# A change to a kernel

A Trainium2 kernel in Tile. Each change is traced through the code before it is run; then its result is given, and at the end why.

## The inputs

From the reference program:

~~~python
kernel_name = 'mk_adaln_d2_jaxref_r8_4d150e'
~~~

The reference program's inputs, by name, type and shape:

~~~text
L0_attn_x: float32 [4, 1024, 128]
L0_attn_qkv_w: float32 [384, 128]
L0_attn_out_w: float32 [128, 128]
L0_attn_out_b: float32 [128]
L0_ffn_router_w: float32 [8, 128]
L0_ffn_expert_w1: float32 [8, 512, 128]
L0_ffn_expert_b1: float32 [8, 512]
L0_ffn_expert_w2: float32 [8, 128, 512]
L0_ffn_expert_b2: float32 [8, 128]
L0_c: float32 [4, 128]
L0_wmod: float32 [128, 768]
L1_attn_in_proj_w: float32 [384, 128]
L1_attn_in_proj_b: float32 [384]
L1_attn_out_proj_w: float32 [128, 128]
L1_attn_out_proj_b: float32 [128]
L1_attn_Qp_w: float32 [64, 128]
L1_attn_Qp_b: float32 [64]
L1_attn_Kp_w: float32 [64, 128]
L1_attn_Kp_b: float32 [64]
L1_attn_Vp_w: float32 [128, 128]
L1_attn_Vp_b: float32 [128]
L1_attn_lam: float32 []
L1_attn_ff1_w: float32 [512, 128]
L1_attn_ff1_b: float32 [512]
L1_attn_ff2_w: float32 [128, 512]
L1_attn_ff2_b: float32 [128]
L1_attn_ln1_g: float32 [128]
L1_attn_ln1_b: float32 [128]
L1_attn_ln2_g: float32 [128]
L1_attn_ln2_b: float32 [128]
L1_ffn_Wr: float32 [128, 8]
L1_ffn_W1: float32 [8, 128, 512]
L1_ffn_b1: float32 [8, 512]
L1_ffn_W2: float32 [8, 512, 128]
L1_ffn_b2: float32 [8, 128]
L1_c: float32 [4, 128]
L1_wmod: float32 [128, 768]
~~~

## The kernel

This version passes the check below. Parts that the changes do not touch are left out, as marked.

~~~python
import math
from contextlib import ExitStack, nullcontext
import concourse.bass as bass
import concourse.tile as tile
from concourse import mybir
from concourse.masks import make_causal_mask, make_identity, make_upper_triangular
from concourse._compat import with_exitstack
F32 = mybir.dt.float32
AF = mybir.ActivationFunctionType
ALU = mybir.AluOpType
AX = mybir.AxisListType
PSUM = bass.MemoryType.PSUM
P = 128
B, T, C = 4, 1024, 128
NT = T // P
NH = T // 512
E, FF, NK = 8, 512, 4
H, DH, R = 16, 8, 64
G = 4
KK = int(T * 0.2)
CAP = int(T / E * 1.25)
PLACES = (640, CAP)
RUNS = (((0, 3), (3, 2)), ((0, 2),))
DEEP = (P, CAP // 2)
FAR = 65536.0
EPS = 1e-5
MASKED = -3.0e38
KEY_MIN, KEY_PAD, KEY_CHOSEN = -88.0, -1000.0, -2000.0
SEEK, AIM, DEV = 5, KK - 8, 0.8532
MID = float(T - (AIM + KK))
WIDE, STAY = 0.5, 0.85
# ... lines 32 to 37 stand in the diff
    nc = tc.nc
    order = ExitStack()
    order.enter_context(tc.manual_schedule())
    const = ctx.enter_context(tc.tile_pool(name="const", bufs=1))
    small = ctx.enter_context(tc.tile_pool(name="small", bufs=2))
    fs_ctx, a0_ctx, f0_ctx = ExitStack(), ExitStack(), ExitStack()
    fs = fs_ctx.enter_context(tc.tile_pool(name="fs", bufs=1))
    a0 = a0_ctx.enter_context(tc.tile_pool(name="a0", bufs=2))
    psb = order.enter_context(tc.tile_pool(name="big", bufs=2, space=PSUM))
    ps = order.enter_context(tc.tile_pool(name="ps", bufs=3, space=PSUM))
    psa = order.enter_context(tc.tile_pool(name="av", bufs=1, space=PSUM))
    def load(name, shape, src, eng=nc.sync, pool=const, **kw):
        t = pool.tile(shape, F32, name=name, **kw)
        eng.dma_start(out=t, in_=src)
        return t
    def rows_from(src, n):
        return src.rearrange("(o r) c -> o r c", o=1).to_broadcast([P, n, C])
    x = const.tile([P, B, NT, C], F32, name="x")
    def load_x(b):
        for h in range(2):
            t0 = b * T + h * 512
# ... lines 59 to 71 left out
    rows = load("rows", [P, len(ROWS), C], rows_from(a["rows"], len(ROWS)))
    row = {n: rows[:, k, :] for k, n in enumerate(ROWS)}
# ... lines 74 to 76 left out
    wm.append(load("wm1", [P, 6 * C], a["wmod1"], nc.sync, a0, bufs=1))
    ident = const.tile([P, P], F32, name="ident")
    make_identity(nc, ident)
    mhalf = const.tile([P, NT], F32, name="mhalf")
    nc.gpsimd.memset(mhalf, -0.5)
    causal = a0.tile([P, P], F32, name="causal", bufs=1)
    make_causal_mask(nc, causal, mask_val=MASKED)
    zero = a0.tile([P, 256], F32, name="zero", bufs=1)
    nc.gpsimd.memset(zero, 0.0)
    earlier = const.tile([P, P], F32, name="earlier")
    make_upper_triangular(nc, earlier, diag=False)
    ones = const.tile([P, P], F32, name="ones")
    nc.gpsimd.memset(ones, 1.0)
    halves = const.tile([P, NT], F32, name="halves")
    nc.gpsimd.memset(halves, 0.5)
# ... lines 92 to 105 stand in the diff
        w2 = wpool.tile([P, E, NK, C], F32, tag="w2", name=f"w2_{l}")
        for e in range(E):
            if l == 0:
                nc.sync.dma_start(out=w1[:, e], in_=a["w1_0"][:, e])
# ... lines 110 to 118 left out
    in_w = const.tile([P, 3, H, DH], F32, name="in_w")
    in_b = const.tile([P, 2], F32, name="in_b")
    o_w = const.tile([P, C], F32, name="o_w")
# ... lines 122 to 125 left out
    for g in range(G):
        for j in range(4):
            to, at = slice((4 * g + j) * DH, (4 * g + j + 1) * DH), slice(32 * j, 32 * j + DH)
            nc.sync.dma_start(out=o_w[to, :], in_=a["o_w"][at, g, :])
            nc.sync.dma_start(out=in_b[to, :], in_=a["in_b"][at, :, g])
    b1 = [load(f"b1_{l}", [P, E * NK], a[f"b1_{l}"]) for l in range(2)]
    v_b = load(
        "v_b", [P, H, DH],
        a["v_b"].rearrange("o (n d) -> o n d", d=32)[:, :, :DH].to_broadcast([P, H, DH]),
    )
    o_b = load("o_b", [P, C], a["o_w"][DH : DH + 1, 0, :].to_broadcast([P, C]))
    two_w = const.tile([P, 2, 2, R], F32, name="two_w")
    two_b = const.tile([P, 2], F32, name="two_b")
# ... lines 139 to 143 left out
    vp_w = load("vp_w", [P, C], a["vp_w"])
    ff1_w = load("ff1_w", [P, FF], a["ff1_w"])
    ff1_b = load("ff1_b", [P, NK], a["ff1_b"])
    ff2_w = load("ff2_w", [P, NK, C], a["ff2_w"])
# ... lines 148 to 153 stand in the diff
    ninth = const.tile([P, 1], F32, name="ninth")
    sig = const.tile([P, 1], F32, name="sig")
    osig = const.tile([P, 1], F32, name="osig")
    hscale = 1.0 / math.sqrt(DH)
    plus = const.tile([P, 1], F32, name="plus")
    gram2 = const.tile([R, 2, R], F32, name="gram2")
    weigh = const.tile([P, 3], F32, name="weigh")
    def constants():
        for e in range(E):
            nc.gpsimd.memset(base[0][:, e : e + 1], float(e * PLACES[0] + 1))
        nc.gpsimd.memset(flags, 0.0)
        yield "G", ("G", 1.0)
        for e in range(E):
# ... lines 167 to 173 stand in the diff
        )
        nc.vector.tensor_scalar_mul(in_b[:, 0:1], in_b[:, 0:1], hscale)
        nc.vector.tensor_scalar(osig, sig, -1.0, 1.0, ALU.mult, ALU.add)
        nc.vector.tensor_scalar_mul(o_b, o_b, sig)
        yield "G!", ("D", 0.8)
        nc.gpsimd.memset(plus[:R], 1.0)
        nc.gpsimd.memset(plus[R:], 0.0)
        nc.gpsimd.memset(gram2, 0.0)
        nc.gpsimd.memset(weigh, 0.0)
        nc.gpsimd.memset(weigh[R:, 0:1], 1.0)
        yield "G", ("G", 0.8)
        nc.gpsimd.tensor_copy(
            in_w.rearrange("p s n d -> p (s n) d"),
            spread.rearrange("p s g (j d) -> p (s g j) d", d=32)[:, :, :DH],
        )
        yield "", ("G", 1.0)
    cols = [const.tile([P, 6, B], F32, name=f"cols{l}") for l in range(2)]
    ga0 = a0.tile([P, B, C], F32, name="ga0", bufs=1)
# ... lines 192 to 194 left out
    gate_b = [gb0, brow1[:, :, 1, :]]
    sc = const.tile([P, 2, B], F32, name="sc")
    def columns(l):
        pc = ps.tile([P, 6, B], F32, tag="ms", name=f"pc{l}")
# ... lines 199 to 212 left out
    def modulated(l):
        columns(l)
        yield "D", ("P", 1.9), ("D", 1.0)
        cl = cols[l]
        if l == 0:
            todo = [
                ([cl[:, k, b : b + 1] for b in range(B)], t)
                for k, t in ((2, ga0), (4, ffn0[:, :, 0]), (3, ffn0[:, :, 1]), (5, gb0))
            ]
        else:
            todo = [([cl[:, k, b : b + 1] for k in (2, 5, 0, 1)], brow1[:, b]) for b in range(B)]
        for k, (src, to) in enumerate(todo):
            wide_ = a0.tile([P, 4, P], F32, tag="wide_", name=f"wide{l}{k}", bufs=1)
            for i, c in enumerate(src):
                nc.vector.tensor_copy(wide_[:, i, :], c.to_broadcast([P, P]))
            yield "", ("D", 0.7)
            pr = ps.tile([P, 4, C], F32, tag="ms", name=f"prm{l}{k}")
            for i in range(4):
                nc.tensor.matmul(pr[:, i, :], lhsT=wide_[:, i, :], rhs=ident, start=True, stop=True)
            nc.scalar.copy(to, pr)
            yield "D", ("P", 1.1), ("A", 0.6)
            if l == 0 and k == 0:
                for b in range(B):
                    nc.vector.tensor_mul(vo_g[:, b, :], vo_w, ga0[:, b, :])
                    nc.vector.tensor_mul(gob[:, b, :], row["out_b"], ga0[:, b, :])
                yield "D", ("D", 2.8)
# ... lines 239 to 242 left out
    def normalized(dst, src, name):
        n = src.shape[1]
        st = small.tile([P, n, 6], F32, tag="ln_st", name=f"st_{name}", bufs=1)
# ... lines 246 to 263 left out
    def spend(*ops, after=None, shared=False, free=free, banks=banks):
        t = free["P"] if after is None else after
        last = ""
        for e, us in ops:
# ... lines 268 to 276 left out
            last = e
# ... lines 278 to 296 left out
    class Part:
# ... lines 298 to 312 left out
        def may(self, n):
# ... lines 314 to 365 left out
        while any(not p.over for p in parts):
# ... lines 367 to 374 left out
    def fours(h):
        return slice(4 * h, 4 * h + 4)
    def normal(dst, src, name, hs=(0, 1)):
        kind = name[:2].replace("0", "1")
        its = [4 * h + k for h in hs for k in range(4)]
        at = slice(its[0], its[-1] + 1)
# ... lines 381 to 401 left out
    def by_gpsimd(op, t, r, hs=(0, 1)):
        for h in hs:
            op(t[:, fours(h), :], t[:, fours(h), :], r(h))
    def rows_of(r, n=NT):
        return r.unsqueeze(1).to_broadcast([P, n, C])
    def transposed(dst, src, ps, name, scale=None, shift=None):
        for h in range(NH):
            pt = ps.tile([P, 4, P], F32, tag="ms", name=f"pt_{name}{h}")
# ... lines 410 to 418 left out
    def routed(l, b, hT, wgt, wgtT, pool, ps, places=None, hs=(0, 1)):
        n = 4 * len(hs)
        behind = l == 0 and b % 2 or hs == (1,)
        before_more = l == 0 and b % 2 == 0 or hs == (0,)
        pl = ps.tile([P, NT, E], F32, tag="ms", name=f"pl{l}{b}")
        pl = pl[:, :n]
        for i in range(n):
            t0 = (4 * hs[0] + i) * P
# ... lines 427 to 483 left out
            pp = ps.tile([P, NT, E], F32, tag="ms", name=f"pp{b}")[:, :n]
# ... lines 485 to 492 left out
        if places is not None:
            into, outof, both = places
            full = new("r_full", [P, NT, E])
            nc.vector.tensor_scalar(full, pp, PLACES[l] - 0.5, FAR, ALU.is_ge, ALU.mult)
            nc.vector.tensor_tensor(full, full, chosen, ALU.mult)
            nc.vector.tensor_tensor(
                lg, pp, base[l].unsqueeze(1).to_broadcast([P, n, E]), ALU.add
            )
            nc.vector.tensor_tensor(lg, lg, full, ALU.add)
            nc.vector.tensor_tensor(lg, lg, chosen, ALU.mult)
            yield "D", ("D", 1.5)
            at = new("r_at", [P, NT, 2])
            nc.vector.tensor_reduce(at[:, :, 0], lg, AX.X, ALU.max)
            nc.vector.tensor_reduce(at[:, :, 1], lg, AX.X, ALU.add)
            nc.vector.tensor_tensor(at[:, :, 1], at[:, :, 1], at[:, :, 0], ALU.subtract)
            nc.vector.tensor_tensor(lg, lg, wide(at[:, :, 0]), ALU.is_equal)
            nc.vector.tensor_tensor(lg, lg, wgt, ALU.mult)
            yield "D", ("D", 1.0)
            nc.vector.tensor_reduce(both[:, :, 0], lg, AX.X, ALU.add)
# ... lines 512 to 521 stand in the diff
        for h in range(NH):
            pw = ps.tile([P, 4, P], F32, tag="ms", name=f"pw{l}{b}{h}")
            for k in range(4):
                nc.tensor.transpose(pw[:E, k, :], wgt[:, 4 * h + k, :], ident)
# ... lines 526 to 529 left out
    def experts(l, w1, w2, act, run=""):
        with tc.tile_pool(name=f"ffn{l}{run}", bufs=2) as fp, tc.tile_pool(
            name=f"ffn_ps{l}{run}", bufs=2, space=PSUM
        ) as ps, tc.tile_pool(name=f"ffn_ps1{l}{run}", bufs=1, space=PSUM) as ps1:
            b2 = load(f"b2_{l}{run}", [E, C], a[f"b2_{l}"], nc.sync, fp, bufs=1)
            hTs, wgts, wgtTs = [], [], []
            for b in range(B):
                xn = fp.tile([P, NT, C], F32, tag="xn", name=f"xn{l}{b}")
                normalized(xn, x[:, b], f"f{l}{b}")
                hT = fp.tile([P, T], F32, tag="hT", bufs=B, name=f"hT{l}{b}")
# ... lines 540 to 563 left out
                py = ps.tile([P, 4, C], F32, tag="py", name=f"py{l}{b}{h}{e}")
# ... lines 565 to 575 left out
            def begin(b, h):
                acc = fp.tile([P, 4, C], F32, tag="acc", name=f"acc{l}{b}{h}")
                pb = ps1.tile([P, 4, C], F32, tag="pb", name=f"pb{l}{b}{h}")
                for i in range(4):
                    t0 = (4 * h + i) * P
# ... lines 581 to 586 left out
            def end(b, h, acc):
                xs = x[:, b, 4 * h : 4 * h + 4, :]
                nc.gpsimd.tensor_mul(acc, acc, rows_of(gate_b[l][:, b, :], 4))
                nc.gpsimd.tensor_add(xs, xs, acc)
                if l == 1:
                    t0 = b * T + h * 512
                    nc.sync.dma_start(
                        out=out[t0 : t0 + 512].rearrange("(i p) c -> p i c", p=P), in_=xs
                    )
            pending = None
            for b in range(B):
                for h in range(NH):
                    acc = begin(b, h)
                    for e in range(E):
                        hid = up(b, h, e)
                        if pending is not None:
                            down(*pending[:5])
                            if pending[2] == E - 1:
                                end(pending[0], pending[1], pending[4])
                        pending = (b, h, e, hid, acc)
# ... lines 607 to 617 stand in the diff
                xh = xn[:, fours(h), :]
                nc.vector.tensor_tensor(xh, xh, rows_of(ffn0[:, b, 0, :], 4), ALU.mult)
                nc.vector.tensor_tensor(xh, xh, rows_of(ffn0[:, b, 1, :], 4), ALU.add)
                yield "D" if h == 0 else "", ("D", 1.4)
            if b:
                yield (lambda: b - 1 in queued), sends0[b - 1].finish
        hT = turn()
        for h in hs:
            pt = ps.tile([P, 4, P], F32, tag="ms", name=f"ptf{l}{b}{h}")
            for k in range(4):
                nc.tensor.transpose(pt[:, k, :], xn[:, 4 * h + k, :], ident)
            pt = pt.rearrange("p k t -> p (k t)")
            if l == 0:
                nc.scalar.copy(hT[:, half(h)], pt)
            else:
                nc.scalar.activation(
                    hT[:, half(h)], pt, AF.Identity,
                    bias=cols[l][:, 3, b : b + 1], scale=cols[l][:, 4, b : b + 1],
                )
            yield "!" if h != hs[-1] else "", ("P", 1.1), ("A", 0.7)
# ... lines 638 to 657 stand in the diff
                )
                tc.declare_no_dep(to.ins, group=f"sent{l}{q}", reason="places differ")
# ... lines 660 to 690 stand in the diff
            e, _, m = u
            if k0 == 0:
                hids[u] = fp.tile([P, NK, most * p], F32, tag="hid", name=f"hid{l}{q}")
            ph = psb.tile([P, 2, 512], F32, tag="big", name=f"ph{l}{q}")
            for k in range(k0, k0 + 2):
                nc.tensor.matmul(
                    ph[:, k - k0, : m * p], lhsT=w1[:, e, k * P : (k + 1) * P],
                    rhs=hss[u][:, : m * p], start=True, stop=True,
                )
            for k in range(k0, k0 + 2):
                nc.scalar.activation(
                    hids[u][:, k, : m * p], ph[:, k - k0, : m * p], act,
                    bias=b1[l][:, e * NK + k : e * NK + k + 1],
                )
        def down(u):
            e, _, m = u
            py = ps.tile([P, m, C], F32, tag="ms", name=f"py{l}{q}")
            for i in range(m):
                for k in range(NK):
                    nc.tensor.matmul(
                        py[:p, i, :], lhsT=hids[u][:, k, i * p : (i + 1) * p],
                        rhs=w2[:, e, k, :], start=(k == 0), stop=(k == NK - 1),
# ... lines 713 to 719 stand in the diff
        for i in range(len(units) + 2):
            if i < len(units):
                u = units[i]
                if i + 2 < len(units):
                    load(units[i + 2])
                pt, hs = shift(u)
                if l:
                    nc.vector.tensor_scalar(
# ... lines 728 to 733 stand in the diff
            if 1 <= i <= len(units):
                u = units[i - 1]
                for k0 in range(0, NK, 2):
                    up(u, k0)
                    us = u[2] * p / 512.0
                    yield "A!" if k0 == 0 else "!", ("P", 2.1 * us), ("A", 0.45 + 0.75 * us)
# ... lines 740 to 749 stand in the diff
                y_of[i] = ys(i)
                for k, y in enumerate(y_of[i]):
# ... lines 752 to 760 stand in the diff
            if i >= 2:
                j = i - 2
# ... lines 763 to 787 stand in the diff
    sg = small.tile([P, 2, B], F32, name="sg")
    nc.scalar.activation(sg, cT, AF.Sigmoid)
    nc.scalar.activation(sig, lam, AF.Sigmoid)
    nc.vector.tensor_mul(sc, sg, cT)
    fold = []
    for k in range(3):
        pt = ps.tile([P, P], F32, tag="ms", name=f"ptw{k}")
        nc.tensor.transpose(pt, qkv[:, k * C : (k + 1) * C], ident)
        fold.append(a0.tile([P, C], F32, name=f"fold{k}", bufs=1))
        nc.vector.tensor_copy(fold[k], pt)
    qk_w = a0.tile([P, C], F32, name="qk_w", bufs=1)
    vo_w = a0.tile([P, C], F32, name="vo_w", bufs=1)
    for lhs, rhs, dst, scale in (
        (fold[0], fold[1], qk_w, 1.0 / math.sqrt(C)), (fold[2], out_w, vo_w, 1.0)
    ):
        pq = ps.tile([P, C], F32, tag="ms", name="pfold")
# ... lines 804 to 808 left out
    def begin0(b):
        xn = a0.tile([P, NT, C], F32, name="xn", bufs=1)
        yield from normal(xn, x[:, b], "a0")
        hT = a0.tile([P, T], F32, name="hT")
        for h in range(NH):
            pt = ps.tile([P, 4, P], F32, tag="ms", name="pta0")
# ... lines 815 to 823 left out
            pq = ps.tile([P, 512], F32, tag="ms", name="pqa0")
# ... lines 825 to 828 left out
        for h in range(NH):
            pv = ps.tile([P, 4, C], F32, tag="ms", name="pva0")
            for k in range(4):
                t0 = (4 * h + k) * P
# ... lines 833 to 856 left out
    def turned0(b, qt, pr):
        prT = a0.tile([P, NT, P], F32, name="prT")
        for k0 in range(0, qt + 1, 4):
            k1 = min(qt + 1, k0 + 4)
            pt = ps.tile([P, 4, P], F32, tag="ms", name="pt0")
# ... lines 862 to 870 left out
    def attended0(b, qt, prT, z):
# ... lines 872 to 879 left out
        nc.vector.scalar_tensor_tensor(xt, pa, rz, xt, ALU.mult, ALU.add)
        spend(("P", (qt + 1) * 0.27), ("D", 0.6))
    before = tc.dram_tile([B, P, NT * C], F32, name="before")
    def sent0(b):
        nc.sync.dma_start(out=before[b], in_=x[:, b].rearrange("p i c -> p (i c)"))
        xn = fs.tile([P, NT, C], F32, tag="xns", name=f"xns{b}", bufs=2)
        def turn():
            return fs.tile([P, T], F32, tag="hTs", name=f"hTs{b}")
        yield from sent_out(0, b, xn, turn, fs)
    tiles = [(b, qt) for b in range(B) for qt in (0, 7, 1, 6, 2, 5, 3, 4)]
    first = Part(modulated(0))
    begins0 = [Part(begin0(b), 18.8, 8 * b - 6.0, 8 * b - 1.0) for b in range(B)]
    sends0 = [Part(sent0(b), 47.5, 8 * b + 9.1, 8 * b + 12.0) for b in range(B)]
# ... lines 893 to 899 stand in the diff
    for _ in range(2):
        begins0[0].go()
    first.finish()
    begins0[0].finish()
    scored, turns = {}, {}
    def slot(n):
        for _ in range(6):
            may = [p for p in beside if p.first <= n and p.fits(0.3 if p in begins0 else 1.0, 1.5)]
            most = max(may, key=lambda p: p.lag(n), default=None)
            if most is None or most.lag(n) <= 0.0:
                return
            most.go()
# ... lines 912 to 923 left out
    drain(beside[len(begins0) + len(sends0) :] + sends0[:2])
    works0 = [
        Part(worked_on(0, q, w1_0, w2_0, b2r0, AF.Gelu, f0), after=[sends0[2 * q + 1]])
# ... lines 927 to 931 left out
    def attention(general):
        with tc.tile_pool(name=f"a1{general}", bufs=1) as ap, ExitStack() as wp_ctx:
# ... lines 934 to 944 left out
            st = {}
            def turned(dst, src, hs=(0, 1)):
                for h in hs:
                    pt = ps.tile([P, 4, P], F32, tag="ms", name="pt1")
# ... lines 949 to 952 left out
            last = None if general else B - 1
# ... lines 954 to 962 left out
                    pq = ps.tile([P, 512], F32, tag="ms", name="pqg")
# ... lines 964 to 980 left out
            def project(b, u):
                yield until(begins[b], "near", b)
                if u >= 2:
                    assert ("qk", u - 1) in st[b]
                g = u % 4
                if b == last:
                    qg, kg, cs = qgs[u % 2], kgs[(0, 2, 1)[u % 3]], half(u // 4)
                else:
                    qg, kg, cs = qgs[u % 2], kgs[u % 2], slice(0, T)
                for s, to, cs in ((1, kg, slice(0, T)), (0, qg, cs)):
                    for j in range(4):
                        n = (4 * g + j) * DH
                        nc.sync.dma_start(
                            out=to[32 * j : 32 * j + DH, cs], in_=qk[b][s, n : n + DH, cs]
                        )
                st[b]["qk", u] = qg, kg
                yield "", ("-", 4.0)
            def begin(b):
# ... lines 999 to 1005 stand in the diff
                    yield "", ("G", 2.5)
                hT = o["hT"] = ap.tile([P, T], F32, tag="hT1", name="hT1")
                yield from turned(hT, h_)
                for h in range(NH):
                    pv = ps.tile([P, 4, C], F32, tag="ms", name="pvh")
                    for k in range(4):
                        t0 = (4 * h + k) * P
                        nc.tensor.matmul(
                            pv[:, k, :], lhsT=hT[:, t0 : t0 + P], rhs=in_w[:, 2].rearrange("p n d -> p (n d)"), start=True, stop=True
                        )
                    pv = pv.rearrange("p k (n d) -> p k n d", d=DH)
                    vb = v_b.unsqueeze(1)
                    if h == 0:
                        nc.vector.tensor_tensor(
                            v_first[b % 2][:, :, :DH], pv[:, 0], v_b, ALU.add
# ... lines 1021 to 1038 left out
                        pq = ps.tile([P, 512], F32, tag="ms", name="pq1")
# ... lines 1040 to 1047 left out
                for h in range(NH):
                    pv = ps.tile([P, 4, C], F32, tag="ms", name="pv1")
                    for k in range(4):
                        t0 = (4 * h + k) * P
# ... lines 1052 to 1067 left out
                pn = ps.tile([P, NT, R], F32, tag="ms", name="pkn")
# ... lines 1069 to 1079 left out
                pg = ps.tile([R, R + 1], F32, tag="ms", name="pg")
# ... lines 1081 to 1091 left out
                    pu = ps.tile([P, 512], F32, tag="ms", name="pu")
# ... lines 1093 to 1100 left out
                pe = ps.tile([P, NT, 3], F32, tag="ms", name="pe")
# ... lines 1102 to 1142 left out
            def ended(b, qt, ex, z):
                if "sp" not in st[b] and (b or not general):
                    yield over(ends[b - 1] if b else gets0[-1])
                if "sp" not in st[b]:
                    st[b]["sp"] = ap.tile([P, NT, C], F32, tag="sp", name="sp")
                exT = wp.tile([P, NT, P], F32, name="exT", bufs=1)
                for h in range(NH):
                    pt = ps.tile([P, 4, P], F32, tag="ms", name="ptk")
# ... lines 1151 to 1155 left out
                po = ps.tile([P, C + 1], F32, tag="ms", name="po1")
# ... lines 1157 to 1313 left out
                pt = ps.tile([P, 4, P], F32, tag="ms", name="ptm")
# ... lines 1315 to 1324 left out
            def maxima(b, g, h):
# ... lines 1326 to 1329 left out
                for q in range(4):
                    t0 = (4 * h + q) * P
# ... lines 1332 to 1349 left out
                pw = ps.tile([P, 512], F32, tag="ms", name="pw")
# ... lines 1351 to 1355 left out
            def values(b, g, h, k, part):
# ... lines 1357 to 1363 left out
                for j in range(4):
                    if k:
                        v = v_more[b % 2][:, k - 1, 4 * g + j, :]
                        to = pav[32 * j : 32 * j + DH + 1, cs]
                    else:
                        v = v_first[b % 2][:, 4 * g + j, :]
                        to = pav[32 * j : 32 * j + 32, cs]
                    nc.tensor.matmul(
                        to, lhsT=v, rhs=pr[:, j, cs], start=(k == 0),
# ... lines 1373 to 1380 left out
            def divided(b, g, h, raw):
                if (g, h) == (0, 0):
                    st[b]["cn"] = ap.tile([P, NT, G, 4, DH], F32, tag="cn", name="cn")
                pr = ps.tile([P, 4, P], F32, tag="ms", name="pr")
# ... lines 1385 to 1394 left out
            def end(b, hs=(0, 1)):
                o = st[b]
                h_, sp = o["h_"], o["sp"]
# ... lines 1398 to 1405 left out
                for h in hs:
                    pdn = ps.tile([P, 4, C], F32, tag="ms", name="pdn")
                    for k in range(4):
                        t0 = (4 * h + k) * P
# ... lines 1410 to 1425 left out
                for q in range(2 * hs[0], 2 * hs[-1] + 2):
                    hid = ap.tile([P, NK, 256], F32, name="hid1")
                    for k0 in range(0, NK, 2):
                        ph = ps.tile([P, 2, 256], F32, tag="ms", name="ph1")
# ... lines 1430 to 1440 left out
                    pf = ps.tile([P, 2, C], F32, tag="ms", name="pf")
# ... lines 1442 to 1448 left out
                    nc.vector.tensor_tensor(xs, pf, xs, ALU.add)
                    yield "!" if q < 2 * hs[-1] + 1 else "D", ("P", 1.8), ("D", 0.45)
                yield from normal(sp, x1, f"l2{b}", hs)
                for t in (row["ln2_g"], row["ln2_b"], brow1[:, b, 0, :]):
                    op = nc.gpsimd.tensor_add if t is row["ln2_b"] else nc.gpsimd.tensor_mul
                    by_gpsimd(op, sp, lambda _: rows_of(t, 4), hs)
                    yield "", ("G", 1.25 * len(hs))
                by_gpsimd(nc.gpsimd.tensor_add, x[:, b], lambda h: sp[:, fours(h), :], hs)
                yield "", ("G", 1.25 * len(hs))
            units = [(b, g, h) for b in range(B) for g in range(G) for h in range(NH)]
            if last:
                units[8 * last :] = [(last, g, h) for h in range(NH) for g in range(G)]
            steps = [(*u, k) for u in units for k in range(NT)]
            per = len(steps) // B
            begins, ends, projects, tops, sends = {}, {}, {}, {}, {}
# ... lines 1464 to 1470 stand in the diff
                yield from sends_of(b, (h,))
            for b in range(B):
                n = b * per
                begins[b] = Part(begin(b), 49.0, n - 45, n - 18)
                for g in range(G):
# ... lines 1476 to 1493 stand in the diff
                elif b < B -  1:
                    parts = [
                        Part(looked(b, 0), 106.0, n - 2, n + 51),
                        Part(looked(b, 1), 106.0, n + 20, n + 62),
# ... lines 1498 to 1505 stand in the diff
                    if b == last:
                        ends[b, f].after = [part]
            sides = [*begins.values(), *projects.values(), *tops.values(), *ends.values()]
# ... lines 1509 to 1512 left out
            def between(n):
                for _ in range(10):
                    may = [p for p in urgent + sides if p.may(n)]
                    now = outlook()
                    worth, best = max(((p.worth(n, now), -i) for i, p in enumerate(may)), default=(0, 0))
                    if worth <= 0.0:
                        return
                    best = may[-best]
                    best.go()
# ... lines 1522 to 1533 left out
            with tc.manual_schedule() if general else nullcontext():
                if general:
                    begins[0].finish()
                else:
                    ys = ap.tile([P, NT, C], F32, tag="sp", name="ys0")
# ... lines 1539 to 1545 stand in the diff
                        begins[b].after = [gets0[b]]
                    sides += gets0[2:]
                    early = Part(prologue(), after=[begins[0], projects[0, 0]])
                    projects[0, 0].after = [begins[0]]
# ... lines 1550 to 1558 left out
                for n, (b, g, h, k) in enumerate(steps):
# ... lines 1560 to 1562 left out
                    for j0 in (0, 2):
# ... lines 1564 to 1569 left out
                        if n % per == 0 and n and j0:
# ... lines 1571 to 1573 left out
                        if b == last and n % per == per // 2 and j0:
# ... lines 1575 to 1578 left out
                for f in range(len(parts)):
                    tops[B - 1, f].finish()
                finish(urgent)
                wp_ctx.close()
# ... lines 1583 to 1597 stand in the diff
            nc.sync.dma_start(out=x[:, b].rearrange("p i c -> p (i c)"), in_=before[b])
        with tc.tile_pool(name="w0g", bufs=1) as wpool:
            w1, w2 = expert_weights(0, wpool)
            experts(0, w1, w2, AF.Gelu, "g")
        with tc.tile_pool(name="bigg", bufs=2, space=PSUM) as psb, tc.tile_pool(
            name="psg", bufs=3, space=PSUM
        ) as ps, tc.tile_pool(name="avg", bufs=1, space=PSUM) as psa:
            attention(1)
        with tc.tile_pool(name="w1g", bufs=1) as wpool:
            w1, w2 = expert_weights(1, wpool)
            experts(1, w1, w2, AF.Relu, "g")
def _laid_out(i):
    import numpy as np
    f = {k: np.asarray(v) for k, v in i.items()}
    def heads(w):
        w = w.reshape(G, 4, DH, *w.shape[1:])
        p = np.zeros((G, 4, 32, *w.shape[3:]), w.dtype)
# ... lines 1615 to 1675 left out
~~~

## The check

Each version is built for the chip and then run in the instruction-level simulator with its race detector on. The run must end, and the outputs must be finite and agree with the reference within bounds. A version can fail by a data race, a semaphore race, a deadlock, NaN or inf, wrong values, a read of memory that it has not written, or a refusal by the build. The simulator fills memory that was never written with NaN and refuses most reads of bytes that still belong to an earlier tile. Tile gives a tile its slot at its first write; tiles of one tag take their slots in the order in which the code first writes them, while other ready work may be reordered; a deadlock over slots is found when the kernel is built. The race detector takes semaphore waits and drains, with what follows from them, as order. Queue order serves between TensorE's matmuls and transposes, except in the row-tile case below; on another engine it does not order a compute instruction's write after an earlier compute instruction's read, whatever the distance. It also counts as data races, when nothing orders them, two engines on one PSUM bank and 32-partition quadrant, reads included; two matmuls from different row tiles of one tiling mode into one bank and quadrant; and two Pool instructions in which different Q7 cores both read or both write the same 16 partitions, the cores being counted from each operand's start partition. A wait on an engine's compute instruction covers its earlier compute instructions. Most reads of SBUF or PSUM bytes last written under another tensor's name are refused, padding included.

## Change 1, to the kernel above

~~~diff
--- before.py
+++ after.py
@@ -32,6 +32,7 @@
 GROUPS, SOON, EARLY_P, EARLY, AHEAD = 3, 0.5, -0.3, -0.1, 0.03
 LOST, LATE = 0.2, 0.5
 TAX_A, TAX_D = (0.4, 3), (1.5, 2)
+LAST = (16, 16, 32, 1, 33, 14, 60, 34, 47, 60)
 ROWS = ["out_b", "vp_b", "ff2_b", "ln1_g", "ln1_b", "ln2_g", "ln2_b"]
 @with_exitstack
 def kernel_body(ctx: ExitStack, tc: tile.TileContext, a: dict, out: bass.AP):
@@ -92,14 +93,21 @@
     sent, done = [], []
     for l, n in enumerate(PLACES):
         of = range(B if l else B // 2)
-        sent.append([tc.dram_tile([E * n, C], F32, name=f"sent{l}{b}") for b in of])
-        done.append([tc.dram_tile([E * n, C], F32, name=f"done{l}{b}") for b in of])
+        sent.append([tc.dram_tile([E * n, C + l], F32, name=f"sent{l}{b}") for b in of])
+        done.append([tc.dram_tile([2 * T if l else E * n, C], F32, name=f"done{l}{b}") for b in of])
+    nowhere = a0.tile([P, 2, C + 1], F32, name="nowhere", bufs=1)
+    nc.gpsimd.memset(nowhere, 0.0)
+    nc.gpsimd.memset(nowhere[:, :, C:], FAR)
+    def fill(t, with_):
+        w = t.shape[0] // (2 * P)
+        nc.sync.dma_start(
+            out=t.rearrange("(p n r) c -> p n (r c)", p=P, n=w),
+            in_=with_.unsqueeze(1).to_broadcast([P, w, 2 * t.shape[1]]),
+        )
     def empty(l, b):
-        n = E * PLACES[l] * C // (P * 256)
-        nc.sync.dma_start(
-            out=sent[l][b].rearrange("(p n r) c -> p n (r c)", p=P, n=n),
-            in_=zero.unsqueeze(1).to_broadcast([P, n, 256]),
-        )
+        fill(sent[l][b], nowhere.rearrange("p r c -> p (r c)") if l else zero)
+        if l:
+            fill(done[l][b], zero)
     empty(0, 0)
     def expert_weights(l, wpool):
         w1 = wpool.tile([P, E, FF], F32, tag="w1", name=f"w1_{l}")
@@ -148,6 +156,8 @@
     for b in range(B):
         empty(1, b)
     place = const.tile([P, 4, 8], F32, name="place")
+    whole = a0.tile([P, NT], mybir.dt.int32, name="whole", bufs=1)
+    goes = const.tile([P, 2, NT], F32, name="goes")
     base = [const.tile([P, E], F32, name=f"base{l}") for l in range(2)]
     flags = const.tile([P, 2, B, NT], F32, name="flags")
     qk = [tc.dram_tile([2, P, T], F32, name=f"qk{b}") for b in range(B)]
@@ -167,7 +177,11 @@
             nc.gpsimd.memset(base[1][:, e : e + 1], float(e * PLACES[1] + 1))
         for k in range(8):
             nc.gpsimd.memset(place[:, :, k : k + 1], float(k))
-        yield "", ("G", 1.5)
+        nc.gpsimd.iota(whole, pattern=[[P, NT]], base=0, channel_multiplier=1)
+        yield "D", ("G", 1.8)
+        nc.vector.tensor_copy(goes[:, 0], whole)
+        nc.vector.tensor_scalar_add(goes[:, 1], goes[:, 0], float(T))
+        yield "", ("D", 0.4)
     def more_constants():
         nc.vector.tensor_reduce(
             ninth, ident.rearrange("p (j d) -> p j d", d=32)[:, :, DH], AX.X, ALU.add
@@ -512,10 +526,10 @@
             nc.vector.tensor_reduce(both[:, :, 1], wgt, AX.X, ALU.add)
             nc.vector.tensor_tensor(both[:, :, 1], both[:, :, 1], both[:, :, 0], ALU.subtract)
             nc.vector.tensor_scalar(into, at, 1.0, None, ALU.subtract)
-            nc.vector.tensor_scalar(
-                outof, at, float(E * PLACES[l]), 1.0, ALU.min, ALU.subtract
-            )
             if l == 0:
+                nc.vector.tensor_scalar(
+                    outof, at, float(E * PLACES[l]), 1.0, ALU.min, ALU.subtract
+                )
                 nc.vector.tensor_reduce(flags[:, 1, b, :], full, AX.X, ALU.max)
             yield "", ("D", 1.0)
             return
@@ -607,11 +621,13 @@
             down(*pending)
             end(pending[0], pending[1], pending[4])
     told = {}
+    done_by = {}
     sent_by = {}
     queued = set()
     def of(l, b):
         return b if l else b // 2
     def sent_out(l, b, xn, turn, fp, hs=(0, 1)):
+        xn_full, xn = xn, xn[:, :, :C]
         yield from normal(xn, x[:, b], f"f{l}", hs)
         if l == 0:
             for h in range(NH):
@@ -638,20 +654,27 @@
         wgt = fp.tile([P, NT, E], F32, tag="wgt", name=f"wgt{l}{b}")
         into = fp.tile([P, NT, 2], mybir.dt.int32, tag="into", name=f"into{l}{b}", bufs=2)
         if (l, b) not in told:
-            outof = const.tile([P, NT, 2], mybir.dt.int32, name=f"outof{l}{b}")
+            outof = None if l else const.tile([P, NT, 2], mybir.dt.int32, name=f"outof{l}{b}")
             told[l, b] = outof, const.tile([P, NT, 2], F32, name=f"both{l}{b}")
         its = slice(4 * hs[0], 4 * hs[-1] + 4)
-        there = [t[:, its] for t in (into, *told[l, b])]
+        there = [t and t[:, its] for t in (into, *told[l, b])]
         yield from routed(l, b, hT, wgt[:, its], None, fp, ps, there, hs)
         if l == 0:
             queued.add(b)
         q = of(l, b)
-        for i in range(its.start, its.stop):
-            for k in range(2):
+        if l == 0:
+            turns_ = [[(i, k) for k in range(2)] for i in range(NT)]
+        else:
+            pairs = range(its.start, its.stop, 2)
+            turns_ = [[(i, k), (i + 1, k)] for k in range(2) for i in pairs]
+        for turn_ in turns_:
+            for i, k in turn_:
+                if l and i == its.start:
+                    nc.gpsimd.tensor_copy(xn_full[:, its, C], goes[:, k, its])
                 to = nc.gpsimd.indirect_dma_start(
                     out=sent[l][q][:],
                     out_offset=bass.IndirectOffsetOnAxis(ap=into[:, i, k : k + 1], axis=0),
-                    in_=xn[:, i, :],
+                    in_=xn_full[:, i, :],
                     in_offset=None,
                     bounds_check=E * PLACES[l] - 1,
                     oob_is_err=False,
@@ -660,31 +683,31 @@
                 tc.add_to_no_dep_group(f"sent{l}{q}", to.ins)
                 sent_by.setdefault((l, q), []).append(to.ins)
             yield "", ("G", 2.6)
+    def behind(reads, writes, reason):
+        for to in writes:
+            tc.add_manual_dep(
+                reads.ins, to.name,
+                mybir.DependencyInfo(mybir.DependencyClass.Sync, mybir.DependencyReason.DATA),
+                reason=reason,
+            )
     def worked_on(l, q, w1, w2, b2r, act, fp):
         n, p = PLACES[l], DEEP[l]
         units = [(e, i0, m) for e in range(E) for i0, m in RUNS[l]]
         most = max(m for _, m in RUNS[l])
-        gots, hss, hids = {}, {}, {}
+        gots, hss, hids, gos = {}, {}, {}, {}
         def at(u, t):
             e, i0, m = u
             return t[l][q][e * n + i0 * p : e * n + (i0 + m) * p].rearrange("(m p) c -> p m c", p=p)
         def load(u):
             m = u[2]
-            gots[u] = fp.tile([P, most, C], F32, tag="got", bufs=4, name=f"got{l}{q}")
+            gots[u] = fp.tile([P, most, C + l], F32, tag="got", bufs=4, name=f"got{l}{q}")
             got = nc.sync.dma_start(out=gots[u][:p, :m], in_=at(u, sent))
-            for to in sent_by[l, q]:
-                tc.add_manual_dep(
-                    got.ins, to.name,
-                    mybir.DependencyInfo(
-                        mybir.DependencyClass.Sync, mybir.DependencyReason.DATA
-                    ),
-                    reason="a place that any of them may have filled",
-                )
+            behind(got, sent_by[l, q], "a place that any of them may have filled")
         def shift(u):
             m = u[2]
             pt = ps.tile([P, m, p], F32, tag="ms", name=f"ptg{l}{q}")
             for i in range(m):
-                nc.tensor.transpose(pt[:, i, :], gots[u][:p, i, :], ident[:p, :p])
+                nc.tensor.transpose(pt[:, i, :], gots[u][:p, i, :C], ident[:p, :p])
             hss[u] = fp.tile([P, most * p], F32, tag="hs", name=f"hs{l}{q}")
             return pt, hss[u][:, : m * p]
         def up(u, k0):
@@ -713,7 +736,21 @@
                     )
             y = fp.tile([P, most, C], F32, tag="y", name=f"y{l}{q}", bufs=3)
             nc.vector.tensor_tensor(y[:p, :m], py[:p], rows_of(b2r[:, e, :], m)[:p], ALU.add)
-            nc.sync.dma_start(out=at(u, done), in_=y[:p, :m])
+            if l == 0:
+                nc.sync.dma_start(out=at(u, done), in_=y[:p, :m])
+                return
+            for i in range(m):
+                to = nc.gpsimd.indirect_dma_start(
+                    out=done[l][q][:],
+                    out_offset=bass.IndirectOffsetOnAxis(ap=gos[u][:p, i : i + 1], axis=0),
+                    in_=y[:p, i, :],
+                    in_offset=None,
+                    bounds_check=2 * T - 1,
+                    oob_is_err=False,
+                )
+                tc.declare_no_dep(to.ins, group=f"done{l}{q}", reason="rows differ")
+                tc.add_to_no_dep_group(f"done{l}{q}", to.ins)
+                done_by.setdefault(q, []).append(to.ins)
         load(units[0])
         load(units[1])
         yield "", ("-", 2.5)
@@ -728,6 +765,8 @@
                         hs, pt.rearrange("c m p -> c (m p)"), cols[1][:, 4, q : q + 1],
                         cols[1][:, 3, q : q + 1], ALU.mult, ALU.add,
                     )
+                    gos[u] = fp.tile([P, most], mybir.dt.int32, tag="go", bufs=4, name=f"go{q}")
+                    nc.vector.tensor_copy(gos[u][:p, : u[2]], gots[u][:p, : u[2], C])
                 else:
                     nc.vector.tensor_copy(hs, pt.rearrange("c m p -> c (m p)"))
                 yield "A!", ("P", 0.25 * u[2]), ("D", 0.15 + u[2] * p * 0.0011)
@@ -740,10 +779,10 @@
             if i >= 2:
                 u = units[i - 2]
                 down(u)
-                yield "!", ("P", 1.07 * u[2]), ("D", 0.15 + 0.13 * u[2])
+                yield "!", ("P", 1.07 * u[2]), ("D", 0.15 + 0.13 * u[2]), ("G", 1.3 * u[2] * l)
         yield "", ("-", 3.0)
-    def fetched(l, b, ys):
-        outof, both = told[l, b]
+    def fetched(b, ys):
+        outof, both = told[0, b]
         y_of = {}
         for i in range(NT + 2):
             if i < NT:
@@ -752,9 +791,9 @@
                     nc.gpsimd.indirect_dma_start(
                         out=y,
                         out_offset=None,
-                        in_=done[l][of(l, b)][:],
+                        in_=done[0][b // 2][:],
                         in_offset=bass.IndirectOffsetOnAxis(ap=outof[:, i, k : k + 1], axis=0),
-                        bounds_check=E * PLACES[l] - 1,
+                        bounds_check=E * PLACES[0] - 1,
                         oob_is_err=False,
                     )
                 spend(("G", 2.1))
@@ -763,25 +802,49 @@
                 acc, y1 = y_of[j]
                 nc.scalar.mul(acc, acc, both[:, j, 0:1])
                 nc.vector.scalar_tensor_tensor(acc, y1, both[:, j, 1:2], acc, ALU.mult, ALU.add)
-                nc.vector.tensor_tensor(acc, acc, gate_b[l][:, b, :], ALU.mult)
+                nc.vector.tensor_tensor(acc, acc, gate_b[0][:, b, :], ALU.mult)
                 nc.vector.tensor_tensor(x[:, b, j, :], x[:, b, j, :], acc, ALU.add)
-                if l and j % 4 == 3:
-                    t0 = b * T + (j - 3) * P
-                    nc.sync.dma_start(
-                        out=out[t0 : t0 + 512].rearrange("(i p) c -> p i c", p=P),
-                        in_=x[:, b, j - 3 : j + 1, :],
-                    )
             yield "DG!", ("-", 2.1), ("D", 1.0 if i >= 2 else 0.0)
+    def taken_in(b, fp):
+        both = told[1, b][1]
+        ys = {}
+        for h in range(NH):
+            for k in range(2):
+                y = ys[h, k] = fp.tile([P, 4, C], F32, tag="ys", bufs=4, name=f"ys{k}")
+                t0 = k * T + h * 512
+                got = nc.sync.dma_start(
+                    out=y, in_=done[1][b][t0 : t0 + 512].rearrange("(i p) c -> p i c", p=P)
+                )
+                behind(got, done_by[b], "a row that any of them may have filled")
+        yield "", ("-", 3.0)
+        for h in range(NH):
+            y0, y1 = ys[h, 0], ys[h, 1]
+            for i in range(4):
+                j = 4 * h + i
+                nc.scalar.mul(y0[:, i], y0[:, i], both[:, j, 0:1])
+                nc.vector.scalar_tensor_tensor(
+                    y0[:, i], y1[:, i], both[:, j, 1:2], y0[:, i], ALU.mult, ALU.add
+                )
+                if i % 2 == 0:
+                    continue
+                at = slice(j - 1, j + 1)
+                yy = y0[:, i - 1 : i + 1]
+                nc.vector.tensor_tensor(yy, yy, rows_of(gate_b[1][:, b, :], 2), ALU.mult)
+                nc.vector.tensor_tensor(x[:, b, at], x[:, b, at], yy, ALU.add)
+                yield "D!", ("A", 0.8), ("D", 1.6)
+            t0 = b * T + h * 512
+            nc.sync.dma_start(
+                out=out[t0 : t0 + 512].rearrange("(i p) c -> p i c", p=P),
+                in_=x[:, b, fours(h)],
+            )
     def feed_forward(rest):
         with tc.tile_pool(name="w1", bufs=1) as wpool, tc.tile_pool(name="f1", bufs=2) as fp:
             w1, w2 = expert_weights(1, wpool)
             b2r = load("b2r1", [P, E, C], rows_from(a["b2_1"], E), nc.sync, wpool)
-            def ys(i):
-                return [fp.tile([P, C], F32, tag="ys", bufs=8, name=f"ys{k}") for k in range(2)]
             works, gets = [], []
             for b in range(B):
                 works.append(Part(worked_on(1, b, w1, w2, b2r, AF.Relu, fp), after=works[-1:]))
-                gets.append(Part(fetched(1, b, ys), after=[works[b], *gets[-1:]]))
+                gets.append(Part(taken_in(b, fp), after=[works[b], *gets[-1:]]))
             works[0].ready = free["P"] + 25.0
             works[B - 1].after.append(rest[-1])
             drain([*rest, works[B - 1], gets[B - 1], *gets[:-1], *works[:-1]])
@@ -893,7 +956,7 @@
     for b in range(2, B):
         sends0[b].after = [sends0[b - 2]]
     beside = [*begins0, *sends0]
-    beside += [Part(constants(), 2.5, 0.0, 3.0), Part(more_constants(), 3, 20.0, 28.0), Part(modulated(1), 12.5, 3.0, 9.0)]
+    beside += [Part(constants(), 3.2, 0.0, 3.0), Part(more_constants(), 3, 20.0, 28.0), Part(modulated(1), 12.5, 3.0, 9.0)]
     for _ in range(3):
         begins0[0].go()
     first.go()
@@ -999,7 +1062,8 @@
                 o = st[b] = {}
                 if b >= 2:
                     yield over(ends[b - 2])
-                h_ = o["h_"] = ap.tile([P, NT, C], F32, tag="h_", bufs=3, name="h_")
+                o["h_full"] = ap.tile([P, NT, C + 1], F32, tag="h_", bufs=3, name="h_")
+                h_ = o["h_"] = o["h_full"][:, :, :C]
                 yield from normal(h_, x[:, b], f"a1{b}")
                 for op, k in ((nc.gpsimd.tensor_mul, 3), (nc.gpsimd.tensor_add, 2)):
                     by_gpsimd(op, h_, lambda _: rows_of(brow1[:, b, k, :], 4))
@@ -1464,7 +1528,7 @@
             def sends_of(b, hs=(0, 1)):
                 def turn():
                     return ap.tile([P, T], F32, tag="x1T", name="hTf")
-                yield from sent_out(1, b, st[b]["h_"], turn, ap, hs)
+                yield from sent_out(1, b, st[b]["h_full"], turn, ap, hs)
             def end_of_half(b, h):
                 yield from end(b, (h,))
             def sends_of_half(b, h):
@@ -1476,18 +1540,18 @@
                     projects[b, g] = Part(project(b, g), 1.0, n + 16 * g - 16, n + 16 * g - 15)
                 if b == last:
                     for h in range(NH):
-                        to = n + 34.0 + 32 * h
-                        ends[b, h] = Part(end_of_half(b, h), 36.0, to, to + 12)
+                        to = n + LAST[7]
+                        ends[b, h] = Part(end_of_half(b, h), 36.0, to, n + LAST[8])
                         sends[b, h] = Part(
-                            sends_of_half(b, h), 26.0, to + 12, to + 25, [ends[b, h]]
+                            sends_of_half(b, h), 26.0, n + LAST[8], n + LAST[9], [ends[b, h]]
                         )
                     for u in range(1, 8):
                         to = n + 8 * u - 13
                         projects[b, u] = Part(project(b, u), 1.0, to, to + 1)
                 else:
-                    ends[b] = Part(end(b), 72.0, n + per + 0.5, n + per + 22)
+                    ends[b] = Part(end(b), 72.0, n + per + 0.5, n + per + (22 if b + 1 != last else LAST[0]))
                     sends[b] = Part(
-                        sends_of(b), 41.0, n + per + 30, n + per + 52, [ends[b]]
+                        sends_of(b), 41.0, n + per + (30 if b + 1 != last else LAST[1]), n + per + (52 if b + 1 != last else LAST[2]), [ends[b]]
                     )
                 if general:
                     parts = [Part(every(b), NT * 80.0, n, n +  per -  1)]
@@ -1498,8 +1562,8 @@
                     ]
                 else:
                     parts = [
-                        Part(looked(b, 0), 106.0, n + 1, n + 33),
-                        Part(looked(b, 1), 106.0, n + 6, n + 58),
+                        Part(looked(b, 0), 106.0, n + LAST[3], n + LAST[4]),
+                        Part(looked(b, 1), 106.0, n + LAST[5], n + LAST[6]),
                     ]
                 for f, part in enumerate(parts):
                     tops[b, f] = part
@@ -1539,7 +1603,7 @@
                     for b in range(B):
                         gets0.append(
                             Part(
-                                fetched(0, b, lambda i: [ys[:, 2 * (i % 4) + k, :] for k in range(2)]),
+                                fetched(b, lambda i: [ys[:, 2 * (i % 4) + k, :] for k in range(2)]),
                                 10, 8.0 * b - 16.0, 8.0 * b - 6.0, [works0[b // 2], *gets0[-1:]],
                             )
                         )
@@ -1583,15 +1647,15 @@
                 if general:
                     ends[B - 1].finish()
                 else:
+                    worst = small.tile([P, 1], F32, name="worst")
+                    nc.vector.tensor_reduce(worst, flags, AX.XYZ, ALU.max)
+                    nc.vector.tensor_scalar(worst, worst, 0.0, None, ALU.not_equal)
+                    pf = ps.tile([1, 1], F32, tag="ms", name="pfl")
+                    nc.tensor.matmul(pf, lhsT=worst, rhs=ones[:, 0:1], start=True, stop=True)
+                    nc.vector.tensor_scalar(again, pf, 0.5, None, ALU.is_gt)
                     feed_forward([ends[last, 0], sends[last, 0], ends[last, 1], sends[last, 1]])
+    again = const.tile([1, 1], mybir.dt.int32, name="again")
     attention(0)
-    again = const.tile([1, 1], mybir.dt.int32, name="again")
-    worst = small.tile([P, 1], F32, name="worst")
-    nc.vector.tensor_reduce(worst, flags, AX.XYZ, ALU.max)
-    nc.vector.tensor_scalar(worst, worst, 0.0, None, ALU.not_equal)
-    pf = ps.tile([1, 1], F32, tag="ms", name="pfl")
-    nc.tensor.matmul(pf, lhsT=worst, rhs=ones[:, 0:1], start=True, stop=True)
-    nc.vector.tensor_scalar(again, pf, 0.5, None, ALU.is_gt)
     order.close()
     with tc.If(nc.values_load(again, min_val=0, max_val=1) > 0):
         for b in range(B):
~~~

### Trace

1. The diff, hunk by hunk.
 - `LAST` adds ten schedule numbers.
 - `sent[1]` rows grow to 129 floats and `done[1]` becomes [2048, 128]. `nowhere` [P,2,129] joins pool `a0`, and `fill` serves both DRAM tensors.
 - `whole` (int32, `a0`) and `goes` (const, [P,2,8]) are added and written in `constants`.
 - `routed` writes `outof` only for l = 0.
 - `sent_out` takes a 129-wide `xn_full` and orders l = 1 scatters by k first. `told` holds None for l = 1.
 - `behind` factors out the manual dependencies.
 - `worked_on`: `got` is C+l wide, tag `go` (bufs 4) is new, and l = 1 results go out by indirect DMA to `done`.
 - `fetched` serves l = 0 only. `taken_in` replaces it for l = 1, with tag `ys` of 4 × [P,4,C].
 - `h_` becomes a slice of `h_full` [P,8,129].
 - Schedule numbers change, and `worst`, `pf` and `again` are computed before `feed_forward`.

2. Do the fills fit? CAP = int(1024/8·1.25) = 160, so `sent[1]` has 1280 rows. Then w = 1280//256 = 5 and the destination is [128,5,258]. `nowhere` flattened is 258 wide, and `2 * t.shape[1]` is 258. For `sent[0]`, 5120 rows give w = 20, width 256, which equals `zero`. For `done[1]`, 2048 rows give w = 8, width 256. All close. `nowhere` is wholly written by `memset(nowhere, 0.0)`, and then column 128 gets 65536. Both memsets start at partition 0, so each Q7 core rewrites only its own partitions, and the overlapping write is tracked by Tile.

3. Are the row numbers right? `iota(whole, pattern=[[P, NT]], base=0, channel_multiplier=1)` gives p + 128·i: 0 at (0,0), 517 at (5,4), 1023 at (127,7). `goes[:, 1]` adds 1024, so the last is 2047. These are exact in fp32. The iota is on GpSimd into SBUF, and the cast and add are on VectorE. `constants` is in `beside` with window 0 to 3, and `drain(beside[len(begins0) + len(sends0) :] + sends0[:2])` finishes it before `attention(0)`. The write is therefore traced before the layer 1 read.

4. Does the column hold the right k at each scatter? For l = 1, b = 0: pairs are 0,2,4,6 and `turns_` is k = 0 over four pairs, then k = 1. At i = 0, k = 0 the line `nc.gpsimd.tensor_copy(xn_full[:, its, C], goes[:, k, its])` writes eight values. Eight scatters then read `xn_full[:, i, :]`. At i = 0, k = 1 the copy rewrites the column while DMAs may still be reading it. Is that a race? The copy is not in group `sent1{q}`, so Tile's access history puts a wait on those DMAs. With hs = (1,), `its` is 4..8, pairs are 4 and 6, and the copy runs at i = 4. The two halves use disjoint columns. Closed by that tracked write-after-read.

5. Are the 129 floats written before they are read? Columns 0..127 come from `normal(xn, ...)` with `xn = xn_full[:, :, :C]`, and column 128 comes from the copy. For l = 0, `xn_full` is [P,8,128], `in_` has 128 floats and `sent[0]` is 128 wide. Widths agree.

6. Can `outof` being None be touched? `t and t[:, its]` keeps None, and `routed` uses `outof` only under `if l == 0`. `into` is still `at` minus 1. An overfull choice is above FAR and falls outside `bounds_check` 1279. Its row in `done[1]` stays zero from the fill, so a dropped choice contributes zero.

7. The work of layer 1: DEEP[1] = 80, RUNS[1] = ((0,2),), so eight units of m = 2. `load` reads rows 160e..160e+159 as [80,2,129] into `got[:80,:2]`, behind all of `sent_by`. `shift` transposes `[:p, i, :C]`, and `gos` takes `gots[u][:p, :2, C]`, float to int32, on VectorE in SBUF. Unused places hold 65536, which exceeds 2047 and is skipped. Used places hold distinct rows, so no index within `bounds_check` repeats; the Trainium skill's DMA page requires unique indices within one scatter.

8. Can tag `go` run out? Unit 0's tile is written at i = 0 and read in `down` at i = 2, when units 1 and 2 also live. At i = 9 `down` takes unit 7. At most three live, with bufs 4. `y` with bufs 3 is freed when its two scatters finish. No cycle: each release depends on earlier program entries.

9. Are the scatters ordered with the zero fill and the readers? The fill is not in group `done1{q}`, so the first scatter waits for it, and later ones are issued by the same Pool queue after that wait. DMA issue order alone would not do, since the DMA page says completion is not FIFO, yet here the fill is already complete at the first issue. For the readers, `behind(got, done_by[b], ...)` adds a Sync dependency on all 16 scatters. `after=[works[b], *gets[-1:]]` makes `done_by[b]` complete when `taken_in` runs.

10. `taken_in`: four `ys` tiles per b, rows k·1024 + h·512 onward, so (1,1) reads 1536..2047. Token j = 4h+i lies at local i, matching p + 128·j. At i = 1, 3 the gate and residual act on two blocks. The output DMA follows the second pair. Next b's tiles wait only for earlier releases.

11. Space: `ys` grows from 8 × 512 to 4 × 2048 bytes, 4096 more; `go` adds 4 × 32 padded bytes; `h_` adds 96; `nowhere` about 1 KiB in `a0`; const loses four `outof` tiles of 64 bytes and gains `goes`. The other tiles of `a1` are left out, so no total can be formed.

12. The early flag test: `again` is made before `attention(0)`. `flags` is cleared in `constants`, and layer 1 `routed` does not write it. `tops[B - 1, f].finish()` precedes the reduction. Whether `end` writes flags is left out. `pf` uses tag `ms`, one bank, and VectorE reads it after the matmul under Tile's wait. `ones` is still in const.

13. Schedule: does `LAST[7]` = 34 for both halves let `ends[last, 1]` run too soon? Formerly its first time was n+66, beyond the loop of 64 steps. `ends[b, f].after = [part]` now holds it behind `looked(b, 1)`, whose window is n+14 to n+60. If that finishes in the loop, `end` for half 1 could be traced before the last `divided` of that half has written `cn`. Any wait inside `end` (lines 1398 to 1405) and the handling at lines 1509 to 1512 and 1571 to 1578 are left out. Other generators carry such guards, for example `yield until(begins[b], "near", b)`. The printed lines show no certain early read, so this stays open.

14. `ends[2]` and `sends[2]` move to n+80 and n+96; `sends` still has `[ends[b]]` as its prerequisite, and `h_` keeps three slots. Nothing there reverses a tracked dependency.

15. Weighing: the data path closes at every printed line. The riskiest new access is the second scatter wave's rewritten column, closed by the copy standing outside the no-dependency group. What remains is the half-1 window of step 13 and the unsummed 4 KiB. The forecast is a pass.

Verdict before the run: it passes the check (chance of passing: 69 in 100).

### Result

The version passed the check.

## Why change 1 passed

A near version failed with a data race:

~~~text
RaceCondition: Single-core race (core 0)
WRITE(sent00_131) without proper synchronization with prior op WRITE(sent00_131) that updates DMASW0_49 to 16, but this WRITE only waited on DMASW0_49 >= 0. Both are SDMA packets (numbered per (queue, engine) ring, over the whole run, in the order their producers registered them): prior is packet #0 on SWDGE queue 0 (qPoolDynamic) engine 0; current is packet #2 on SWDGE queue 0 (qPoolDynamic) engine 0: same ring (engine 0), but no packet from #0 up to (not including) #2 carries DMB or WB, and a bit on the later packet itself orders nothing before it. Remedy: DMB or WB on the earlier packet (or [cut]
[cut]
~~~

From that version to this one:

~~~diff
--- before.py
+++ after.py
@@ -664,7 +664,8 @@
         q = of(l, b)
         if l == 0:
-            turns_ = [((i, k) for k in range(2)) for i in range(NT)]
+            turns_ = [[(i, k) for k in range(2)] for i in range(NT)]
         else:
-            turns_ = [((i + d, k) for d in range(2)) for k in range(2) for i in range(its.start, its.stop, 2)]
+            pairs = range(its.start, its.stop, 2)
+            turns_ = [[(i, k), (i + 1, k)] for k in range(2) for i in pairs]
         for turn_ in turns_:
             for i, k in turn_:
~~~

The riskiest spot is the set of scatters into `sent`. They are grouped by `tc.declare_no_dep(to.ins, group=f"sent{l}{q}", reason="places differ")`, so Tile keeps no direct dependency of one on another, and they are safe only while each (i, k) is issued once. `turns_ = [[(i, k) for k in range(2)] for i in range(NT)]` keeps that true: the inner lists are built at once, giving 16 distinct pairs for layer 0.

The near version put generators there. By Python's rule, a generator reads its enclosing `i` only when consumed. By then the outer comprehension has ended with i = 7, so all eight turns yield (7, 0), (7, 1). The same places of `sent00` are written eight times with no wait from one write to the next, which is the WRITE against WRITE the message reports. The message does not name the pair; packets #0 and #2 on one ring are likely the first and third scatters, both (7, 0). Its "same ring" remark agrees with the Trainium skill's DMA page: DMAs through one engine are not ordered.

Blocks 0 to 6 would also never be sent. In layer 1 every turn would yield (6, 1), (7, 1) for a full `its`, so `if l and i == its.start` would never fire and column 128 would stay unwritten (not run).

On a chip. No chip run of this version is shown, and a pass in the simulator leaves that open.

The trace in hindsight. The forecast was right. Step 4 decided most: it ran the layer 1 pairs by hand and closed the rewritten column. The trace never asked whether the scatters sharing a no-dependency group repeat a pair, and never listed layer 0's 16 pairs; step 7 tested distinctness only for `done`. The pass settles the unsummed growth of step 11 and, in the simulator, the early half-1 window of step 13. Steps 11, 12 and 13 rested partly on left-out lines, and step 8's "No cycle" was asserted more than traced.

To carry over. When scatters are declared free of dependencies because their places differ, list the index pairs the loop really yields; a generator nested in a comprehension reads the outer loop variable late and can repeat the last one.
